# A change to a kernel

A Trainium2 kernel in raw Bass. Each change is traced through the code before it is run; then its result is given, and at the end why.

## The inputs

From the reference program:

~~~python
kernel_name = 'mk_seq_preln_d1_jaxref_r2_b5c8cb'
~~~

The reference program's inputs, by name, type and shape:

~~~text
L0_attn_x: float32 [4, 2048, 512]
L0_attn_conv_w: float32 [512, 1, 4]
L0_attn_conv_b: float32 [512]
L0_attn_Win: float32 [512, 80]
L0_attn_b_in: float32 [80]
L0_attn_Wout: float32 [16, 512]
L0_attn_b_out: float32 [512]
L0_attn_A_log: float32 [16]
L0_ffn_w_router: float32 [512, 64]
L0_ffn_b_router: float32 [64]
L0_ffn_we_gate: float32 [64, 512, 256]
L0_ffn_we_up: float32 [64, 512, 256]
L0_ffn_we_down: float32 [64, 256, 512]
L0_ffn_ws_gate: float32 [512, 256]
L0_ffn_ws_up: float32 [512, 256]
L0_ffn_ws_down: float32 [256, 512]
~~~

## The kernel

This version passes the check below. Parts that the changes do not touch are left out, as marked.

~~~python
from contextlib import ExitStack
import concourse.bass as bass
from concourse import mybir
ALU = mybir.AluOpType
ACT = mybir.ActivationFunctionType
AX = mybir.AxisListType
F32 = mybir.dt.float32
F32R = mybir.dt.float32r
BF16 = mybir.dt.bfloat16
I32 = mybir.dt.int32
U32 = mybir.dt.uint32
P = 128
B, L, D = 4, 2048, 512
T = B * L
DC = D // P
N_STATE, TAPS = 16, 4
PROJ = 3 * N_STATE
E, F, TOPK = 64, 256, 8
# ... lines 19 to 24 left out
ROW = D + E
# ... lines 26 to 28 left out
SUB = 4
# ... lines 30 to 42 left out
def constants(nc, k):
    with ExitStack() as ctx:
# ... lines 45 to 55 left out
        made = ctx.enter_context(nc.semaphore("consts_made"))
        cleared = ctx.enter_context(nc.semaphore("consts_cleared"))
        dve_made = ctx.enter_context(nc.semaphore("consts_dve_made"))
        R = B * N_STATE
        block = ctx.enter_context(nc.Block())
        @block.gpsimd
        def _(pool):
            nc.gpsimd.memset(k.bias_raw[:], 0.0).then_inc(cleared, 1)
# ... lines 64 to 82 left out
        def _(dve):
            nc.vector.memset(k.zeros[:], 0.0).then_inc(dve_made, 1)
            nc.vector.memset(k.wout_raw[:], 0.0).then_inc(dve_made, 1)
# ... lines 86 to 99 left out
            nc.vector.tensor_scalar(is_first[:], block_f[:], 0.0, float((SUB - 1) * L - P), ALU.is_equal, ALU.mult)
# ... lines 101 to 103 left out
            nc.vector.tensor_scalar(step[:], in_group[:], 0.0, float(P - SUB * L), ALU.is_equal, ALU.mult)
            dve.drain()
            nc.vector.scalar_tensor_tensor(out=step[:], in0=step[:], scalar=float(L), in1=is_first[:], op0=ALU.add,
# ... lines 107 to 110 left out
        def _(sp):
            sp.wait_ge(dve_made, 1)
            sp.dma_start(k.router_bias[:], k.b_router.partition_broadcast(P)).then_inc(k.wout_loaded, 16)
            sp.dma_start(k.rows[T:T + P, :], k.zeros[:]).then_inc(k.zeros_stored, 16)
            sp.dma_start(k.out[T:T + P, :], k.zeros[:, 0:D]).then_inc(k.zeros_stored, 16)
def ssm_inputs(nc, k):
    QT = 4
    QL = L // QT
    HB = 64
    with ExitStack() as ctx:
        def sb(name, shape, dt=F32):
            return ctx.enter_context(nc.sbuf_tensor(name, shape, dt))
        def ps(name, shape, dt=F32):
            return ctx.enter_context(nc.psum_tensor(name, shape, dt))
        def sem(name):
            return ctx.enter_context(nc.semaphore("a_" + name))
        x_in = sb("a_x", [P, 2, SUB, D])
# ... lines 128 to 132 left out
        xn = sb("a_xn", [P, SUB, D])
        xT_high = sb("a_xT_high", [P, DC, L + 2], F32R)
# ... lines 135 to 168 left out
        NT = L // P
        H = L // 2
        def keep_last(eng, half, late):
            at, to, first = HB * half, B * N_STATE * late + N_STATE * (B - 1), half + H * late
# ... lines 173 to 175 left out
        def _(sp):
            def load_wout():
                states = B * N_STATE
                for b in range(B):
                    for at in (0, states):
                        sp.dma_start(k.wout_raw[at + N_STATE * b:at + N_STATE * (b + 1), b, :], k.Wout) \
                            .then_inc(k.wout_loaded, 16)
                for at in (states, states + 32):
                    for b in range(B):
                        sp.dma_start(k.bias_raw[at:at + 1, b, :], k.b_out.unsqueeze(0)).then_inc(k.wout_loaded, 16)
# ... lines 186 to 193 left out
            def load_delta(half):
                rows = k.proj[half, 0].rearrange("b n l -> (b n) l")
                for late in range(2):
                    at = B * N_STATE * late
                    sp.dma_start(k.delta_parts[at:at + N_STATE * (B - 1), half, :],
                                 rows[0:N_STATE * (B - 1), H * late:H * late + H]).then_inc(k.delta_loaded, 16)
            peeled(sp, B, batch)
            sp.wait_ge(proj_stored, 96 * (B - 1))
            for half in range(2):
                load_delta(half)
            sp.wait_ge(proj_ready, QT * B - 1)
            for half in range(2):
                keep_last(sp, half, 0)
            sp.wait_ge(proj_ready, QT * B)
            sp.wait_ge(last_set, B)
# ... lines 209 to 211 left out
        def _(pool):
            with pool.Fori(0, B * QT // 2) as n:
# ... lines 214 to 217 left out
        def _(v):
            for x in (xT_high, xT_low):
                for at in (0, L + 1):
                    nc.vector.memset(x[:, :, at:at + 1].bitcast(F32), 0.0).then_inc(edges, 1)
            nc.vector.memset(proj[HB:P, L:L + 1], 0.0).then_inc(edges, 1)
# ... lines 223 to 236 left out
            def keep_low(b, q, s):
# ... lines 238 to 241 left out
                nc.vector.tensor_tensor(xT_low[:, :, at:at + P], turned[s][:], xT_high[:, :, at:at + P].bitcast(F32),
                                        ALU.subtract).then_inc(xT_low_ready, 1)
            def split_weights():
# ... lines 245 to 262 left out
                nc.vector.tensor_tensor(wtap_low[:], wtap[:], wtap_high[:].bitcast(F32), ALU.subtract)
                v.drain().then_inc(w_ready, 1)
            def batch(b):
                for q in range(QT):
                    next_b, next_q = (b, q + 1) if q + 1 < QT else (b + 1, 0)
                    begun = isinstance(b, int) and b == 0 and q == 0
                    more = (not isinstance(next_b, int) or next_b < B) and not begun
# ... lines 270 to 287 left out
            peeled(v, B, batch)
        @block.tensor
        def _(pe):
# ... lines 291 to 329 left out
            peeled(pe, B, batch)
            for part in range(4):
                project(B - 1, QT - 1, part)
        @block.scalar
        def _(act):
# ... lines 335 to 342 left out
            for j, w in enumerate((k.ws_gate, k.ws_up)):
# ... lines 344 to 354 left out
            def keep_high(b, q, s):
# ... lines 356 to 358 left out
                nc.scalar.copy(xT_high[:, :, at:at + P], turned[s][:]).then_inc(xT_high_ready, 1)
# ... lines 360 to 368 left out
            def store(b):
                act.drain()
                nc.scalar.copy(proj[0:PROJ, L - 1:L], b48[:]).then_inc(last_set, 1)
                act.wait_ge(last_set, b + 1)
                last = isinstance(b, int) and b == B - 1
                for j in range(1 if last else 0, 3):
                    for half in range(2):
                        at = HB * half + N_STATE * j
                        act.dma_start(k.proj[half, j, b], proj[at:at + N_STATE, half:L + half]) \
                            .then_inc(k.last_stored if last else proj_stored, 16)
            def batch(b):
                for q in range(QT):
                    last = isinstance(b, int) and b == B - 1 and q == QT - 1
# ... lines 382 to 395 left out
                    if isinstance(b, int) and b == 0 and q == 2:
                        act.wait_ge(k.shared_loaded, 16 * 4)
                        nc.scalar.copy(k.w_gu_high[:], k.w_gu[:])
                    if isinstance(b, int) and b == 0 and q == 3:
                        nc.scalar.copy(k.w_down_high[:], k.w_down[:])
            normalize(0, 0, 0)
            peeled(act, B, batch)
            keep_product(B - 1, QT - 2)
            keep_product(B - 1, QT - 1)
            store(B - 1)
def scan_states(nc, k):
    R = B * N_STATE
    H = L // 2
    with ExitStack() as ctx:
        def sb(name, shape, dt=F32):
            return ctx.enter_context(nc.sbuf_tensor("s_" + name, shape, dt))
        def sem(name):
            return ctx.enter_context(nc.semaphore("s_" + name))
        part = sb("part", [P, 2, 2, H])
        delta = sb("delta", [P, H])
        half_col = sb("half_col", [P, 1])
        minus_one = sb("minus_one", [P, 1])
        carry = sb("carry", [P, 1])
        a_log = sb("a_log", [P, 1])
        e_a = sb("e_a", [P, 1])
        is_big = sb("is_big", [P, 1])
        is_small = sb("is_small", [P, 1])
        a_safe = sb("a_safe", [P, 1])
        neg_e_a = sb("neg_e_a", [P, 1])
        scale_big = sb("scale_big", [P, 1])
        neg_small = sb("neg_small", [P, 1])
        sixth = sb("sixth", [P, 1])
        t0 = sb("t0", [P, H])
        t1 = sb("t1", [P, H])
        t2 = sb("t2", [P, H])
        t3 = sb("t3", [P, H])
        t4 = sb("t4", [P, H])
        a_loaded = sem("a_loaded")
        w_high_ready = sem("w_high_ready")
# ... lines 435 to 440 stand in the diff
        small_ready = sem("small_ready")
        delta_ready = sem("delta_ready")
        bc_ready = sem("bc_ready")
        act_step = sem("act_step")
        log_ready = sem("log_ready")
        softplus_ready = sem("softplus_ready")
        block = ctx.enter_context(nc.Block())
        bm, cm = (part[:, j, 0, :] for j in range(2))
        @block.sync
        def _(sp):
            for at in range(0, P, N_STATE):
                sp.dma_start(a_log[at:at + N_STATE, :], k.A_log.unsqueeze(1)).then_inc(a_loaded, 16)
            def load(j, half, sem):
                rows = k.proj[half, j].rearrange("b n l -> (b n) l")
                for late in range(2):
                    sp.dma_start(part[R * late:R * late + R, j - 1, half, :],
                                 rows[:, H * late:H * late + H]).then_inc(sem, 16)
            sp.wait_ge(k.last_stored, 16 * 4)
            for j in (1, 2):
                for half in range(2):
                    load(j, half, loaded_bc)
            sp.wait_ge(k.zeros_stored, 32)
        @block.gpsimd
# ... lines 464 to 477 stand in the diff
            pool.wait_ge(loaded_bc, 16 * 8)
            for x in range(2):
                nc.gpsimd.tensor_tensor(part[:, x, 0, :], part[:, x, 0, :], part[:, x, 1, :],
# ... lines 481 to 486 stand in the diff
            nc.scalar.activation(t1[:], t0[:], ACT.Sigmoid).then_inc(act_step, 1)
            act.drain()
# ... lines 489 to 497 stand in the diff
            nc.scalar.activation(t2[:], t0[:], ACT.Identity, scale=sixth[:], bias=half_col[:]).then_inc(affine_ready, 1)
            act.drain()
            nc.scalar.activation(t4[:], t1[:], ACT.Identity, scale=2.0, bias=minus_one[:]).then_inc(affine_ready, 1)
            act.wait_ge(product_ready, 1)
            nc.scalar.activation(t2[:], t2[:], ACT.Identity, scale=is_small[:], bias=is_small[:]).then_inc(affine_ready, 1)
            for late in range(2):
                act.wait_ge(states_made, late + 1)
                for copy in range(2):
                    nc.scalar.copy(k.states[0:R, copy, H * late:H * late + H],
# ... lines 507 to 512 stand in the diff
            v.drain()
            nc.vector.tensor_tensor(k.w_gu_low[:], k.w_gu[:], k.w_gu_high[:].bitcast(F32), ALU.subtract)
            nc.vector.tensor_tensor(k.w_down_low[:], k.w_down[:], k.w_down_high[:].bitcast(F32), ALU.subtract)
            v.wait_ge(exp_ready, 1)
            nc.vector.tensor_scalar(is_big[:], e_a[:], A_EPS, None, ALU.is_ge)
            nc.vector.tensor_scalar(is_small[:], e_a[:], A_EPS, None, ALU.is_lt)
            nc.vector.tensor_scalar(neg_e_a[:], e_a[:], -1.0, None, ALU.mult).then_inc(small_ready, 1)
            nc.vector.tensor_scalar(neg_small[:], e_a[:], A_EPS, -1.0, ALU.min, ALU.mult)
            v.drain()
            nc.vector.tensor_tensor(a_safe[:], e_a[:], is_small[:], ALU.max)
            nc.vector.tensor_scalar(sixth[:], neg_small[:], 1.0 / 6.0, None, ALU.mult).then_inc(small_ready, 1)
            v.drain()
            nc.vector.reciprocal(scale_big[:], a_safe[:])
            v.drain()
            nc.vector.tensor_scalar(scale_big[:], scale_big[:], is_big[:], -1.0, ALU.mult, ALU.mult)
            v.wait_ge(log_ready, 2)
            nc.vector.reciprocal(t4[:], t3[:])
            v.drain()
            nc.vector.scalar_tensor_tensor(out=t4[:], in0=t4[:], scalar=-1.0, in1=t1[:], op0=ALU.add, op1=ALU.mult)
            v.drain()
            nc.vector.scalar_tensor_tensor(out=t4[:], in0=t4[:], scalar=-1.0, in1=t2[:], op0=ALU.add, op1=ALU.add)
            v.drain()
            nc.vector.scalar_tensor_tensor(out=t0[:], in0=delta[:], scalar=0.0, in1=t4[:], op0=ALU.max,
                                           op1=ALU.subtract).then_inc(softplus_ready, 1)
            v.drain()
            v.wait_ge(act_step, 2)
            nc.vector.tensor_scalar(t3[:], t1[:], -1.0, 1.0, ALU.mult, ALU.add)
            v.drain()
            nc.vector.reciprocal(t3[:], t3[:])
            v.wait_ge(affine_ready, 1)
            nc.vector.scalar_tensor_tensor(out=t2[:], in0=t2[:], scalar=neg_small[:], in1=t0[:], op0=ALU.mult,
                                           op1=ALU.mult).then_inc(product_ready, 1)
            v.drain()
            v.wait_ge(affine_ready, 2)
            nc.vector.tensor_tensor(t1[:], t1[:], t3[:], ALU.mult)
            nc.vector.scalar_tensor_tensor(out=t4[:], in0=t4[:], scalar=scale_big[:], in1=t3[:], op0=ALU.mult,
                                           op1=ALU.mult)
# ... lines 550 to 556 left out
            nc.vector.tensor_tensor_scan(t2[0:R, :], t1[0:R, :], t4[0:R, :], 0.0, ALU.mult, ALU.add)
            v.drain()
            nc.vector.tensor_copy(carry[R:P, :], t2[0:R, H - 1:H])
            nc.vector.tensor_tensor(t3[0:R, :], cm[0:R], t2[0:R, :], ALU.mult).then_inc(states_made, 1)
            v.drain()
            nc.vector.tensor_tensor_scan(t2[R:P, :], t1[R:P, :], t4[R:P, :], carry[R:P, :], ALU.mult, ALU.add)
            v.drain()
            nc.vector.tensor_tensor(t0[0:R, :], cm[R:P], t2[R:P, :], ALU.mult).then_inc(states_made, 1)
            v.drain()
            for late in range(2):
                cols = slice(H * late, H * late + H)
                v.wait_ge(high_ready, 2 * late + 1)
                nc.vector.tensor_tensor(k.states[R:P, 0, cols], t3[0:R, :] if late == 0 else t0[0:R, :],
                                        k.states[0:R, 0, cols].bitcast(F32), ALU.subtract)
def token_tiles(nc, k):
    G = L // P
    with ExitStack() as ctx:
        def sb(name, shape, dt=F32):
            return ctx.enter_context(nc.sbuf_tensor("t_" + name, shape, dt))
        def ps(name, shape, dt=F32):
            return ctx.enter_context(nc.psum_tensor("t_" + name, shape, dt))
        def sem(name):
            return ctx.enter_context(nc.semaphore("t_" + name))
        x_in = sb("x_in", [P, SUB, D])
        chs = sb("chs", [P, 2, 2, P], F32R)
        x1 = sb("x1", [P, 2, SUB, D])
        stats = sb("stats", [P, SUB, 6])
        moments = sb("moments", [P, SUB, 2])
        var_eps = sb("var_eps", [P, SUB])
        rstd = sb("rstd", [P, SUB])
        shift = sb("shift", [P, SUB])
        xn = sb("xn", [P, 2, SUB, D])
        xT = sb("xT", [P, 2, DC, P])
        xT_high = sb("xT_high", [P, 2, DC, P], F32R)
        xT_low = sb("xT_low", [P, 2, DC, P], F32R)
        sig = sb("sig", [P, 2, F])
        silu = sb("silu", [P, 2, F])
# ... lines 594 to 600 stand in the diff
        lo4 = sb("lo4", [P, SUB, GROUPS, 4])
        hi2 = sb("hi2", [P, SUB, GROUPS, 2])
        mid2 = sb("mid2", [P, SUB, GROUPS, 2])
        lo2 = sb("lo2", [P, SUB, GROUPS, 2])
        hi1 = sb("hi1", [P, SUB, GROUPS])
        mid1 = sb("mid1", [P, SUB, GROUPS])
        lo1 = sb("lo1", [P, SUB, GROUPS])
        gscore = sb("gscore", [P, SUB, GROUPS])
        gsorted = sb("gsorted", [P, SUB, GROUPS])
        g_above = sb("g_above", [P, SUB, GROUPS])
        g_tied = sb("g_tied", [P, SUB, GROUPS])
        n_above = sb("n_above", [P, SUB])
        ones8 = sb("ones8", [P, GROUPS])
        g_rank = sb("g_rank", [P, SUB, GROUPS])
        g_open = sb("g_open", [P, SUB, GROUPS])
        masked = sb("masked", [P, SUB, E])
        top = sb("top", [P, SUB, TOPK])
        struck = sb("struck", [P, SUB, E])
        chosen = sb("chosen", [P, 2, SUB, E], BF16)
        picked = sb("picked", [P, SUB, E])
# ... lines 621 to 627 stand in the diff
        ps_r = ps("ps_r", [P, SUB, E])
        ps_h = ps("ps_h", [P, FC, P])
        ps_gu = [ps(f"ps_gu{i}", [P, 2, F]) for i in range(2)]
        ps_o = ps("ps_o", [P, D])
        ps_count = ps("ps_count", [E, SUB, P])
        first_y = (ps_y[:], ps_o[:], ps_gu[0][:].rearrange("p j f -> p (j f)"), ps_gu[1][:].rearrange("p j f -> p (j f)"))
        x_loaded = [sem(f"x_loaded{i}") for i in range(SUB)]
        chs_ready = sem("chs_ready")
        y_done = sem("y_done")
        x1_made = sem("x1_made")
        var_ready = sem("var_ready")
        rstd_ready = sem("rstd_ready")
        shift_ready = sem("shift_ready")
        normed = sem("normed")
        xn_stored = [sem(f"xn_stored{i}") for i in range(2)]
        xt_done = sem("xt_done")
        xT_ready = sem("xT_ready")
        xT_high_ready = sem("xT_high_ready")
        xT_low_ready = sem("xT_low_ready")
        r_done = sem("r_done")
        scored = sem("scored")
        gu_done = sem("gu_done")
        sig_ready = sem("sig_ready")
        h_made = sem("h_made")
        ht_done = sem("ht_done")
        hT_high_ready = sem("hT_high_ready")
# ... lines 654 to 663 stand in the diff
        ranks_loaded = sem("ranks_loaded")
        block = ctx.enter_context(nc.Block())
        rows = k.rows[0:T, :].rearrange("(b j p) d -> b j p d", j=G, p=P)
        out = k.out[0:T, :].rearrange("(b j p) d -> b j p d", j=G, p=P)
        def walk(eng, step):
            def pair(n, first, last):
                for half in range(2):
                    g = 2 * n + half
                    behind = half if first else 2
                    ahead = 1 - half if last else 2
                    for s in range(SUB):
                        step(g, half, s, behind, ahead)
            pair(0, True, False)
            pair(1, False, False)
            with eng.Fori(2, G // 2 - 1) as n:
                pair(n, False, False)
            pair(G // 2 - 1, False, True)
        @block.sync
        def _(sp):
            def load_x(g, s):
                sp.wait_ge(x1_made, SUB * g + s + 1)
                sp.dma_start(x_in[:, s, :], k.x_blocks[s, g]).then_inc(x_loaded[s], 16)
            def store_xn(g, half, s):
                sp.wait_ge(normed, SUB * g + s + 1)
                sp.dma_start(rows[s, g, :, 0:D], xn[:, half, s, :]).then_inc(xn_stored[half], 16)
            def store_weights(g):
                sp.wait_ge(weights_ready, g + 1)
                for s in range(SUB):
                    sp.dma_start(rows[s, g, :, D:ROW], weights[:, s, :]).then_inc(weights_stored, 16)
            def store_counts(g, half):
                sp.wait_ge(counts_kept, g + 1)
                sp.dma_start(k.counts[bass.ds(SUB * g, SUB)].rearrange("s e t -> e s t"), counts[:, half]) \
                    .then_inc(counts_stored[half], 16)
            def load_ranks(at, to):
                sp.dma_start(k.ranks[at:to, :, 0:P], k.counts[at:to]).then_inc(ranks_loaded, 16)
            def store_out(g, s):
                sp.wait_ge(out_made, SUB * g + s + 2)
                sp.dma_start(out[s, g], y_out[:, s, :]).then_inc(out_stored[s], 16)
            def step(g, half, s, behind, ahead):
                if ahead >= 2:
                    load_x(g + 2, s)
                if ahead >= 1 and s >= 2:
                    for t in (2 * s - 4, 2 * s - 3):
                        store_xn(g + 1, 1 - half, t)
                if s >= 2:
                    store_out(g, s - 2)
                elif behind >= 1:
                    store_out(g - 1, s + 2)
                if s == 0 and behind >= 2:
                    store_weights(g - 2)
                if s == 2 and behind >= 2:
                    store_counts(g - 2, half)
            for g in range(2):
                for s in range(SUB):
                    load_x(g, s)
# ... lines 719 to 741 stand in the diff
            def deviation(g):
                pool.wait_ge(var_ready, g + 1)
                after(pool, normed, SUB * g)
                nc.gpsimd.tensor_tensor(rstd[:], var_eps[:], k.nhalf[:], ALU.pow).then_inc(rstd_ready, 1)
            def weigh(g, half):
                pool.wait_ge(chosen_ready, g + 1)
                after(pool, weights_ready, g)
                nc.gpsimd.tensor_tensor(picked[:], scores[:, half], chosen[:, half], ALU.mult)
                pool.drain()
                nc.gpsimd.tensor_tensor(partial[:], picked[:, :, 0:E // 2], picked[:, :, E // 2:E], ALU.add)
                pool.drain()
                width = E // 4
                while width >= 1:
                    nc.gpsimd.tensor_tensor(partial[:, :, 0:width], partial[:, :, 0:width],
                                            partial[:, :, width:2 * width], ALU.add)
                    pool.drain()
                    width //= 2
                nc.gpsimd.tensor_scalar(total[:], partial[:, :, 0], 1e-20, 1.0 / ROUTED_SCALE, ALU.add, ALU.mult)
                pool.drain()
                nc.gpsimd.tensor_tensor(total[:], total[:], inverse[:], ALU.pow)
                pool.drain()
                after(pool, weights_stored, 16 * SUB * g)
                nc.gpsimd.tensor_tensor(weights[:], picked[:], total[:].unsqueeze(2).to_broadcast([P, SUB, E]),
                                        ALU.mult).then_inc(weights_ready, 1)
            def step(g, half, s, behind, ahead):
                if s == 1 and ahead >= 1:
                    deviation(g + 1)
                if s == SUB - 1 and behind >= 1:
                    weigh(g - 1, 1 - half)
            nc.gpsimd.memset(inverse[:], -1.0)
            pool.drain()
            deviation(0)
            walk(pool, step)
            weigh(G - 1, 1)
        @block.tensor
        def _(pe):
            pe.sem_inc(xt_done, 2 * SUB)
# ... lines 779 to 781 left out
            def ssm_out(g, half, s):
# ... lines 783 to 789 left out
                nc.tensor.matmul(bank[:], chs[:, half, 0, :], k.wout_high[:, s, :], start=True,
                                 stop=False)
                nc.tensor.matmul(bank[:], chs[:, half, 1, :], k.wout_low[:, s, :], start=False,
# ... lines 793 to 801 left out
            def gate_up(g, s, turned):
# ... lines 803 to 805 left out
                for j, (x, w) in enumerate(((xT_high, k.w_gu_high), (xT_high, k.w_gu_low), (xT_low, k.w_gu_high))):
# ... lines 807 to 822 left out
            def down(g, s):
# ... lines 824 to 826 left out
                for j, (x, w) in enumerate(((hT_high, k.w_down_high), (hT_high, k.w_down_low), (hT_low, k.w_down_high))):
# ... lines 828 to 887 left out
            turn_h(G - 1, SUB - 1)
            down(G - 1, SUB - 1)
            count(G - 1, 1)
        @block.scalar
        def _(act):
# ... lines 893 to 896 left out
            def copy_states(g, half):
                after(act, y_done, SUB * (g - 1))
                nc.scalar.copy(chs[:, half], k.states[:, :, bass.ds(P * g, P)].bitcast(F32)).then_inc(chs_ready, 1)
# ... lines 900 to 906 left out
            def keep_x(g, s):
# ... lines 908 to 910 left out
                nc.scalar.copy(xT[:, s % 2], ps_x[:]).then_inc(xT_ready, 1)
                nc.scalar.copy(xT_high[:, s % 2], ps_x[:]).then_inc(xT_high_ready, 1)
# ... lines 913 to 923 left out
            def keep_h(g, s):
# ... lines 925 to 927 left out
                nc.scalar.copy(hT_high[:, s % 2], ps_h[:]).then_inc(hT_high_ready, 1)
            def keep_counts(g, half):
                act.wait_ge(counted, g + 1)
                after(act, counts_stored[half], 8 * (g - half))
                nc.scalar.copy(counts[:, half], ps_count[:]).then_inc(counts_kept, 1)
# ... lines 933 to 962 left out
            keep_h(G - 1, SUB - 1)
            for half in range(2):
                keep_counts(G - 2 + half, half)
        @block.vector
        def _(v):
# ... lines 968 to 992 left out
            def keep_low(g, s):
# ... lines 994 to 996 left out
                nc.vector.tensor_tensor(xT_low[:, s % 2], ps_x[:], xT_high[:, s % 2].bitcast(F32),
                                        ALU.subtract).then_inc(xT_low_ready, 1)
            def keep_h_low(g, s):
# ... lines 1000 to 1002 left out
                nc.vector.tensor_tensor(hT_low[:, s % 2], ps_h[:], hT_high[:, s % 2].bitcast(F32),
                                        ALU.subtract).then_inc(hT_low_ready, 1)
# ... lines 1005 to 1012 left out
            def finish(g, half, s):
                i = SUB * g + s
                v.wait_ge(o_done, i + 3)
                after(v, out_stored[s], 16 * g)
                nc.vector.tensor_tensor(y_out[:, s, :], x1[:, half, s, :], ps_o[:], ALU.add).then_inc(out_made, 1)
# ... lines 1018 to 1120 left out
            keep_h_low(G - 1, SUB - 1)
            open_groups()
            finish(G - 1, 1, SUB - 2)
            choose(G - 1, 1)
            finish(G - 1, 1, SUB - 1)
def tile_table(nc, k):
    Q = TILES // P + 1
    with ExitStack() as ctx:
        def sb(name, shape, dt=F32):
            return ctx.enter_context(nc.sbuf_tensor("q_" + name, shape, dt))
# ... lines 1131 to 1136 left out
        this = sb("this", [P, Q])
        before = sb("before", [P, Q])
        expert = sb("expert", [P, Q])
        order = sb("order", [P, Q])
# ... lines 1141 to 1164 left out
        def ps(name, shape):
            return ctx.enter_context(nc.psum_tensor("q_" + name, shape, F32))
# ... lines 1167 to 1172 left out
        made = ctx.enter_context(nc.semaphore("q_made"))
        stored = ctx.enter_context(nc.semaphore("q_stored"))
        pairs_stored = ctx.enter_context(nc.semaphore("q_pairs_stored"))
        totalled = ctx.enter_context(nc.semaphore("q_totalled"))
        upto_made = ctx.enter_context(nc.semaphore("q_upto_made"))
        upto_turned = ctx.enter_context(nc.semaphore("q_upto_turned"))
        of_tile_made = ctx.enter_context(nc.semaphore("q_of_tile_made"))
        begins_made = ctx.enter_context(nc.semaphore("q_begins_made"))
        spread_out = ctx.enter_context(nc.semaphore("q_spread_out"))
        block = ctx.enter_context(nc.Block())
        @block.vector
        def _(v):
# ... lines 1185 to 1206 left out
            nc.vector.tensor_tensor(begins[:], ends[:], ps_turned[:, 1, 0:1], ALU.subtract)
# ... lines 1208 to 1218 left out
            for q in range(Q):
                for j, (tile, what, of) in enumerate(((this, expert, ones), (this, order, used),
# ... lines 1221 to 1223 left out
            nc.vector.tensor_tensor(order_of[:], order_of[:], used[:], ALU.subtract)
# ... lines 1225 to 1236 left out
            nc.vector.tensor_tensor(first[:], first[:], k.tile_f[:], ALU.subtract)
# ... lines 1238 to 1252 left out
            v.drain().then_inc(made, 1)
            for i, (at, to) in enumerate(((0, 512), (512, TABLE))):
                v.wait_ge(spread_out, 2 * i + 2)
                nc.vector.scalar_tensor_tensor(out=k.begin[:, at:to], in0=k.tile_row[0:NB, at:to], scalar=float(-P),
                                               in1=ps_begin[i][:, 0:to - at], op0=ALU.mult, op1=ALU.add)
                nc.vector.tensor_tensor(k.rank[:, at:to], k.rank_row[:, at:to], ps_first[i][:, 0:to - at], ALU.subtract)
            by_eight = pairs_row[:].rearrange("o (m s) f -> o m s f", s=UNROLL)
            by_four = pairs_row[:].rearrange("o (m s) f -> o m s f", s=SHORT)
            packed_eight = k.packed[:].rearrange("o (m s) -> o m s", s=UNROLL)
            packed_four = k.packed[:].rearrange("o (m s) -> o m s", s=SHORT)
            v.wait_ge(pairs_stored, 32)
            for t in range(UNROLL - 2, 0, -1):
                nc.vector.scalar_tensor_tensor(
                    out=places[:], in0=by_eight[:, :, UNROLL - 1, 0] if t == UNROLL - 2 else places[:],
                    scalar=float(WSLOTS), in1=by_eight[:, :, t, 0], op0=ALU.mult, op1=ALU.add)
                if t >= SHORT:
                    nc.vector.scalar_tensor_tensor(
                        out=experts[:], in0=by_four[:, :, SHORT - 1, 1] if t == UNROLL - 2 else experts[:],
                        scalar=float(E), in1=by_four[:, :, t - SHORT, 1], op0=ALU.mult, op1=ALU.add)
                v.drain()
            nc.vector.scalar_tensor_tensor(out=packed_eight[:, :, 0], in0=places[:], scalar=float(WSLOTS),
                                           in1=by_eight[:, :, 0, 0], op0=ALU.mult, op1=ALU.add)
            nc.vector.tensor_copy(packed_four[:, :, 1], experts[:])
        @block.tensor
        def _(pe):
            totals = k.ranks[:, :, P - 1]
            nc.tensor.matmul(ps_total[:], k.left[:], totals, start=True, stop=True).then_inc(totalled, 1)
            nc.tensor.matmul(ps_base[:], totals, k.ahead[:], start=True, stop=True).then_inc(totalled, 1)
            nc.tensor.matmul(ps_step[:], k.is_ahead[:], totals, start=True, stop=True).then_inc(totalled, 1)
            pe.wait_ge(upto_made, 1)
            nc.tensor.transpose(ps_turned[:, 0, :], upto[:], k.ident[:])
            nc.tensor.transpose(ps_turned[:, 1, :], tiles[:], k.ident[:]).then_inc(upto_turned, 1)
            pe.wait_ge(of_tile_made, 1)
            pe.wait_ge(begins_made, 2)
            for i, (at, to) in enumerate(((0, 512), (512, TABLE))):
                nc.tensor.matmul(ps_begin[i][:, 0:to - at], base[:], of_tile[:, at:to], start=True,
                                 stop=True).then_inc(spread_out, 1)
                nc.tensor.matmul(ps_first[i][:, 0:to - at], begins_row[:], of_tile[:, at:to], start=True,
# ... lines 1291 to 1296 stand in the diff
            sp.wait_ge(pairs_stored, 16)
            sp.dma_start(pairs_row[:], k.pairs.unsqueeze(0)).then_inc(pairs_stored, 16)
            sp.wait_ge(stored, 16)
            sp.dma_start(k.tiles[:], k.table.rearrange("t f -> (t f)").unsqueeze(0)).then_inc(stored, 16)
            sp.wait_ge(stored, 32)
def expert_tiles(nc, k):
    XS, YS = 8, 8
    AHEAD_FIND, AHEAD_IDS, AHEAD_X = 12, 7, 5
    AHEAD_W, WS = 6, 4
    RETIRE = 3
    with ExitStack() as ctx:
        def sb(name, shape, dt=F32):
            return ctx.enter_context(nc.sbuf_tensor("e_" + name, shape, dt))
        def ps(name, shape, dt=F32):
            return ctx.enter_context(nc.psum_tensor("e_" + name, shape, dt))
        def sem(name):
            return ctx.enter_context(nc.semaphore("e_" + name))
        W = 2 * DC * F + FC * D
        DOWN = 2 * DC * F
        w_raw = sb("w_raw", [P, 2, W])
        w_high = sb("w_high", [P, WSLOTS, W], F32R)
        w_low = sb("w_low", [P, WSLOTS, W], F32R)
        x_ids = sb("x_ids", [P, UNROLL], U32)
        y_ids = sb("y_ids", [P, UNROLL], U32)
        x = sb("x", [P, XS, ROW])
        weight = sb("weight", [P, UNROLL])
        xT_high = sb("xT_high", [P, 2, DC, P], F32R)
        xT_low = sb("xT_low", [P, 2, DC, P], F32R)
        silu = sb("silu", [P, 2, F])
        h = sb("h", [P, 2, F])
        hT_high = sb("hT_high", [P, 2, FC, P], F32R)
        hT_low = sb("hT_low", [P, 2, FC, P], F32R)
        y = sb("y", [P, YS, D])
        past = sb("past", [NB, SHORT, P], BF16)
        rest = sb("rest", [P, SHORT])
        below = sb("below", [P, 2, P])
        tokens = sb("tokens", [P, SHORT])
# ... lines 1334 to 1338 left out
        ps_y = [ps(f"ps_y{i}", [P, D]) for i in range(2)]
# ... lines 1340 to 1353 left out
        w_high_ready = [sem(f"w_high_ready{part}") for part in range(2)]
# ... lines 1355 to 1409 left out
        def _(sp):
            words = Words(sp)
            def load_weights(i, s):
# ... lines 1413 to 1415 left out
                after(sp, w_high_ready[0], i - WS + 1)
# ... lines 1417 to 1465 left out
        def _(pe):
# ... lines 1467 to 1475 left out
            def turn_x(i, s):
                pe.wait_ge(gathered[s % XS], 16 // XS * (i - s % XS) + 16)
                after(pe, xT_low_ready, i)
                chunks = x[:, s % XS, 0:D].rearrange("p (q c) -> p c q", c=DC)
# ... lines 1480 to 1485 left out
            def find(i, experts):
                pe.wait_ge(marked, i + SHORT)
                after(pe, picked, i)
                for t, e in enumerate(experts):
# ... lines 1490 to 1568 left out
        def _(act):
            words = Words(act)
            def split_high(i, s, part):
# ... lines 1572 to 1577 left out
                split_weights(act, words, s, lambda half, place: nc.scalar.copy(
                    w_high[:, bass.ds(place, 1), PARTS[part]], w_raw[:, bass.ds(half, 1), PARTS[part]]))
                act.drain().then_inc(w_high_ready[part], 1)
            def keep_x(i, s, slot):
# ... lines 1582 to 1584 left out
                nc.scalar.copy(xT_high[:, s % 2], ps_x[:]).then_inc(xT_high_ready, 1)
                after(act, retired, i - YS + 2)
                nc.scalar.copy(y_ids[:, bass.ds(slot, 1)], tile_ids[:, bass.ds(i, 1)])
                after(act, y_made, i - UNROLL + 1)
                nc.scalar.copy(weight[:, bass.ds(slot, 1)],
                               x[:, bass.ds(slot, 1), bass.ds(e + D, 1)].rearrange("p o d -> p (o d)")) \
# ... lines 1591 to 1595 left out
            def keep_h(i, s):
                act.wait_ge(ht_done, i + 1)
                after(act, y_done, i - 1)
                nc.scalar.copy(hT_high[:, s % 2], ps_h[:]).then_inc(hT_high_ready, 1)
            def take_ids(i, column):
                act.wait_ge(picked, i + 1)
                nc.scalar.copy(x_ids[:, bass.ds(column, 1)], tile_ids[:, bass.ds(i, 1)]).then_inc(ids_ready, 1)
# ... lines 1603 to 1627 left out
        def _(v):
            words = Words(v)
            def split_low(i, s, part):
                v.wait_ge(w_high_ready[part], i + 1)
                v.sem_inc(dve_begun, 1)
                split_weights(v, words, s, lambda half, place: nc.vector.tensor_tensor(
                    w_low[:, bass.ds(place, 1), PARTS[part]], w_raw[:, bass.ds(half, 1), PARTS[part]],
                    w_high[:, bass.ds(place, 1), PARTS[part]].bitcast(F32), ALU.subtract))
                v.drain().then_inc(w_low_ready[part], 1)
            def keep_low(i, s):
                v.wait_ge(xT_high_ready, i + 1)
                after(v, gu_done, i - 1)
                nc.vector.tensor_tensor(xT_low[:, s % 2], ps_x[:], xT_high[:, s % 2].bitcast(F32),
                                        ALU.subtract).then_inc(xT_low_ready, 1)
            def keep_h_low(i, s):
                v.wait_ge(hT_high_ready, i + 1)
                after(v, y_done, i - 1)
                nc.vector.tensor_tensor(hT_low[:, s % 2], ps_h[:], hT_high[:, s % 2].bitcast(F32),
                                        ALU.subtract).then_inc(hT_low_ready, 1)
# ... lines 1647 to 1661 left out
            def pick(i, t):
                v.wait_ge(found, i + t + 2)
                nc.vector.tensor_tensor(rest[:, t:t + 2], k.rank[:, bass.ds(i + t, 2)], ps_find[t // 2][:, :, P],
                                        ALU.subtract)
# ... lines 1666 to 1704 left out
def program(nc, x, conv_w, conv_b, Win, b_in, Wout, b_out, A_log, w_router, b_router,
            we_gate, we_up, we_down, ws_gate, ws_up, ws_down, out):
    with ExitStack() as ctx:
        def sb(name, shape, dt=F32):
            return ctx.enter_context(nc.sbuf_tensor(name, shape, dt))
# ... lines 1710 to 1727 left out
        k.proj = nc.dram_tensor("ssm_proj", [2, PROJ // N_STATE, B, N_STATE, L], F32).ap()
# ... lines 1729 to 1731 left out
        k.table = nc.dram_tensor("tile_table", [(TILES // P + 1) * P, 3], I32).ap()
# ... lines 1733 to 1739 left out
        k.packed = sb("packed", [1, TABLE], I32)
        with ExitStack() as early:
            def sb(name, shape, dt=F32):
                return early.enter_context(nc.sbuf_tensor(name, shape, dt))
            k.tri = sb("tri", [P, P], BF16)
            k.neg_tri = sb("neg_tri", [P, P], BF16)
            k.ahead = sb("ahead_bf", [NB, NB], BF16)
            k.is_ahead = sb("is_ahead", [NB, NB], BF16)
            k.left = sb("left", [NB, P], BF16)
            k.nhalf = sb("nhalf", [P, SUB])
            k.euler = sb("euler", [P, 1])
            k.tile_i = sb("tile_i", [P, TILES // P + 1], I32)
            k.tile_f = sb("tile_f", [P, TILES // P + 1])
            k.tile_row = sb("tile_row", [P, TABLE])
            k.rank_row = sb("rank_row", [P, TABLE])
            k.router_bias = sb("router_bias", [P, E])
            k.shared_rows = sb("shared_rows", [P, DC * (L + 2)], F32R)
            k.states = k.shared_rows[:, 0:2 * L].rearrange("p (c l) -> p c l", c=2)
            k.wout_high, k.wout_low = (k.shared_rows[:, at:at + B * D].rearrange("p (b d) -> p b d", b=B)
                                       for at in (2 * L, 2 * L + B * D))
            k.w_gu_high = sb("w_gu_high", [P, 2, DC, F], F32R)
            k.w_gu_low = sb("w_gu_low", [P, 2, DC, F], F32R)
            k.w_down_high = sb("w_down_high", [P, FC, D], F32R)
            k.w_down_low = sb("w_down_low", [P, FC, D], F32R)
            k.w_r = sb("w_r", [P, DC, E])
            k.wout_loaded = early.enter_context(nc.semaphore("wout_loaded"))
            k.shared_loaded = early.enter_context(nc.semaphore("shared_loaded"))
            k.delta_loaded = early.enter_context(nc.semaphore("delta_loaded"))
            k.last_stored = early.enter_context(nc.semaphore("last_stored"))
            k.delta_parts = k.w_gu_low[:].bitcast(F32).rearrange("p j c f -> p (j c f)").rearrange("p (h l) -> p h l", h=2)
            k.zeros_stored = early.enter_context(nc.semaphore("zeros_stored"))
            with ExitStack() as raw:
                k.zeros, k.wout_raw, k.bias_raw, k.w_gu, k.w_down = (
                    raw.enter_context(nc.sbuf_tensor(name, shape, F32)) for name, shape in
                    (("zeros", [P, ROW]), ("wout_raw", [P, B, D]), ("bias_raw", [P, B, D]),
                     ("w_gu", [P, 2, DC, F]), ("w_down", [P, FC, D])))
                k.proj_rows = raw.enter_context(nc.sbuf_tensor("proj_rows", [P, L + 1], F32))
# ... lines 1777 to 1782 stand in the diff
_INS = ["L0_attn_x", "L0_attn_conv_w", "L0_attn_conv_b", "L0_attn_Win", "L0_attn_b_in", "L0_attn_Wout", "L0_attn_b_out",
        "L0_attn_A_log", "L0_ffn_w_router", "L0_ffn_b_router", "L0_ffn_we_gate", "L0_ffn_we_up", "L0_ffn_we_down",
        "L0_ffn_ws_gate", "L0_ffn_ws_up", "L0_ffn_ws_down"]
def kernel(**inputs):
    import numpy as np
    import concourse.bacc as bacc
    from concourse.bass_utils import run_bass_kernel_spmd
    nc = bacc.Bacc("TRN2", target_bir_lowering=False, num_devices=1)
    arrays, args = {}, []
    for name in _INS:
        a = np.ascontiguousarray(inputs[name])
        arrays["in_" + name] = a
        args.append(nc.dram_tensor("in_" + name, a.shape, mybir.dt.from_np(a.dtype), kind="ExternalInput").ap())
    args.append(nc.dram_tensor("out_0", (T + P, D), F32, kind="ExternalOutput").ap())
    program(nc, *args)
    result = run_bass_kernel_spmd(nc, [arrays], core_ids=[0])
    return result.results[0]["out_0"][:T].reshape(B, L, D)
~~~

## The check

Each version is built for the chip and then run in the instruction-level simulator with its race detector on. The run must end, and the outputs must be finite and agree with the reference within bounds. A version can fail by a data race, a semaphore race, a deadlock, NaN or inf, wrong values, a read of memory that it has not written, or a refusal by the build. The simulator fills memory that was never written with NaN and refuses most reads of bytes that still belong to an earlier tile.

## Change 1, to the kernel above

~~~diff
--- before.py
+++ after.py
@@ -435,6 +435,7 @@
         states_made = sem("states_made")
         high_ready = sem("high_ready")
         affine_ready = sem("affine_ready")
+        bias_high_ready = sem("bias_high_ready")
         product_ready = sem("product_ready")
         loaded_bc = sem("loaded_bc")
         exp_ready = sem("exp_ready")
@@ -464,14 +465,16 @@
         def _(pool):
             nc.gpsimd.memset(half_col[:], 0.5)
             nc.gpsimd.memset(minus_one[:], -1.0)
+            pool.drain()
+            nc.gpsimd.memset(k.states[R:P, 1, :].bitcast(F32), 1.0)
+            pool.drain()
+            pool.wait_ge(w_high_ready, 1)
+            nc.gpsimd.tensor_tensor(k.wout_low[0:R], k.wout_raw[0:R], k.wout_high[0:R].bitcast(F32), ALU.subtract)
+            pool.drain()
             pool.wait_ge(a_loaded, P)
             nc.gpsimd.tensor_tensor(e_a[:], k.euler[:], a_log[:], ALU.pow).then_inc(exp_ready, 1)
             pool.drain()
-            nc.gpsimd.memset(k.states[R:P, 1, :].bitcast(F32), 1.0)
-            pool.drain()
-            pool.wait_ge(w_high_ready, 2)
-            nc.gpsimd.tensor_tensor(k.wout_low[0:R], k.wout_raw[0:R], k.wout_high[0:R].bitcast(F32), ALU.subtract)
-            pool.drain()
+            pool.wait_ge(bias_high_ready, 1)
             nc.gpsimd.tensor_tensor(k.wout_low[R + 32:P], k.bias_raw[R + 32:P], k.wout_low[R + 32:P].bitcast(F32),
                                     ALU.subtract)
             pool.drain()
@@ -481,6 +484,8 @@
                                         ALU.add).then_inc(bc_ready, 1)
         @block.scalar
         def _(act):
+            act.wait_ge(k.wout_loaded, 16 * (4 * B + 1))
+            nc.scalar.copy(k.wout_high[:], k.wout_raw[:]).then_inc(w_high_ready, 1)
             act.wait_ge(delta_ready, 1)
             nc.scalar.activation(t0[:], delta[:], ACT.Abs)
             act.drain()
@@ -489,9 +494,6 @@
             nc.scalar.activation(t2[:], t1[:], ACT.Ln).then_inc(log_ready, 1)
             act.drain()
             nc.scalar.activation(t3[:], t2[:], ACT.Sigmoid).then_inc(log_ready, 1)
-            act.wait_ge(k.wout_loaded, 16 * (4 * B + 1))
-            nc.scalar.copy(k.wout_high[:], k.wout_raw[:]).then_inc(w_high_ready, 1)
-            nc.scalar.copy(k.wout_low[R:P], k.bias_raw[R:P]).then_inc(w_high_ready, 1)
             act.wait_ge(softplus_ready, 1)
             act.wait_ge(small_ready, 2)
             nc.scalar.activation(t1[:], t0[:], ACT.Sigmoid, scale=neg_e_a[:]).then_inc(act_step, 1)
@@ -507,6 +509,8 @@
                                    t3[0:R, :] if late == 0 else t0[0:R, :]).then_inc(high_ready, 1)
         @block.vector
         def _(v):
+            v.wait_ge(k.wout_loaded, 16 * (4 * B + 1))
+            nc.vector.tensor_copy(k.wout_low[R:P], k.bias_raw[R:P]).then_inc(bias_high_ready, 1)
             v.wait_ge(k.delta_loaded, 16 * 8)
             nc.vector.tensor_tensor(delta[:], k.delta_parts[:, 0, :], k.delta_parts[:, 1, :], ALU.add) \
                 .then_inc(delta_ready, 1)
@@ -594,7 +598,7 @@
         h = sb("h", [P, 2, F])
         hT_high = sb("hT_high", [P, 2, FC, P], F32R)
         hT_low = sb("hT_low", [P, 2, FC, P], F32R)
-        y_out = sb("y_out", [P, SUB, D])
+        y_out = k.y_out
         scores = sb("scores", [P, 2, SUB, E])
         biased = sb("biased", [P, SUB, E])
         hi4 = sb("hi4", [P, SUB, GROUPS, 4])
@@ -621,7 +625,7 @@
         partial = sb("partial", [P, SUB, E // 2])
         total = sb("total", [P, SUB])
         inverse = sb("inverse", [P, SUB])
-        weights = sb("weights", [P, SUB, E])
+        weights = k.weights
         counts = sb("counts", [E, 2, SUB, P], BF16)
         ps_y = ps("ps_y", [P, D])
         ps_x = ps("ps_x", [P, DC, P])
@@ -654,10 +658,10 @@
         hT_low_ready = sem("hT_low_ready")
         o_done = sem("o_done")
         out_made = sem("out_made")
-        out_stored = [sem(f"out_stored{i}") for i in range(SUB)]
+        out_stored = k.out_stored
         chosen_ready = sem("chosen_ready")
         weights_ready = sem("weights_ready")
-        weights_stored = sem("weights_stored")
+        weights_stored = k.weights_stored
         counted = sem("counted")
         counts_kept = sem("counts_kept")
         counts_stored = [sem(f"counts_stored{i}") for i in range(2)]
@@ -719,23 +723,20 @@
             for s in range(SUB):
                 store_xn(0, 0, s)
             walk(sp, step)
-            for s in (SUB - 2, SUB - 1):
-                store_out(G - 1, s)
+            store_out(G - 1, SUB - 2)
+            store_weights(G - 2)
             for half in range(2):
                 sp.wait_ge(counts_stored[half], 16 * (G // 2 - 1))
             load_ranks(0, SUB * (G - 2))
-            for half, g in enumerate((G - 2, G - 1)):
-                store_counts(g, half)
+            store_counts(G - 2, 0)
+            store_out(G - 1, SUB - 1)
+            store_counts(G - 1, 1)
             for half in range(2):
                 sp.wait_ge(counts_stored[half], 16 * G // 2)
             load_ranks(SUB * (G - 2), NB)
-            for g in (G - 2, G - 1):
-                store_weights(g)
-            for s in range(SUB):
-                sp.wait_ge(out_stored[s], 16 * G)
+            store_weights(G - 1)
             for half in range(2):
                 sp.wait_ge(xn_stored[half], 16 * SUB * G // 2)
-            sp.wait_ge(weights_stored, 16 * SUB * G)
             sp.wait_ge(ranks_loaded, 32)
         @block.gpsimd
         def _(pool):
@@ -1291,6 +1292,9 @@
                                  stop=True).then_inc(spread_out, 1)
         @block.sync
         def _(sp):
+            for sent in k.out_stored:
+                sp.wait_ge(sent, 16 * (L // P))
+            sp.wait_ge(k.weights_stored, 16 * SUB * (L // P))
             sp.wait_ge(made, 1)
             sp.dma_start(k.pairs.rearrange("(q p) f -> p q f", p=P), pairs[:]).then_inc(pairs_stored, 16)
             sp.dma_start(k.table.rearrange("(q p) f -> p q f", p=P), table[:]).then_inc(stored, 16)
@@ -1777,6 +1781,10 @@
                 constants(nc, k)
                 ssm_inputs(nc, k)
                 scan_states(nc, k)
+            k.out_stored = [early.enter_context(nc.semaphore(f"out_stored{i}")) for i in range(SUB)]
+            k.weights_stored = early.enter_context(nc.semaphore("weights_stored"))
+            k.y_out = sb("y_out", [P, SUB, D])
+            k.weights = sb("weights", [P, SUB, E])
             token_tiles(nc, k)
             tile_table(nc, k)
         expert_tiles(nc, k)
~~~

### Trace

1. The hunks, in order.
 a. `scan_states` gains semaphore `bias_high_ready`.
 b. Pool: the memset of `k.states[R:P, 1, :]` and the subtract into `k.wout_low[0:R]` move before `pow`. The wait becomes `w_high_ready, 1`, and `bias_high_ready, 1` guards the subtract on `[R + 32:P]`.
 c. ACT: the `wout_loaded` wait and `k.wout_high` copy move to the front. The copy into `k.wout_low[R:P]` leaves ACT.
 d. DVE: it waits for `wout_loaded`, then does `tensor_copy` into `k.wout_low[R:P]` with `bias_high_ready`.
 e. `token_tiles`: `y_out`, `weights`, `out_stored` and `weights_stored` become `k.` objects.
 f. SP tail of `token_tiles`: reordered, and the final waits on `out_stored` and `weights_stored` removed.
 g. `tile_table` SP: those waits appear at the front.
 h. `program`: five semaphores and two SBUF tensors are made on `early`, before `token_tiles`.

2. Is the `wout_loaded` count exact? The `router_bias` DMA gives 16. `load_wout` gives B·2 = 8 DMAs for Wout and 2·B = 8 for the bias, so the total is 17·16 = 272 = `16 * (4 * B + 1)`. The wait needs every increment, so no subset can meet it. Two engines waiting on it consume nothing.

3. Can ACT or Pool now read the staging rows too early? ACT reads `wout_raw` after 272. Pool reads `wout_raw[0:R]` and `wout_high[0:R]` after `w_high_ready` 1, which the ACT copy sets on completion, itself after 272. DVE reads `bias_raw[R:P]` after 272. Pool reads `bias_raw[96:128]` and `wout_low[96:128]` after `bias_high_ready` 1. Every edge is a completion increment on the producing instruction.

4. Do the writers of `wout_low` collide? Pool writes partitions 0–63 and DVE 64–127. Pool then rewrites 96–127 in place after DVE. `wout_high` occupies columns 4096–6143 and `wout_low` 6144–8191 of `shared_rows`, whose width is 4·2050 = 8200. The states use columns 0–4095. ACT's write of all 128 partitions of `wout_high` meets none of these. The states memset covers partitions 64–127, copy 1; ACT later writes partitions 0–63 and DVE writes 64–127, copy 0. All are disjoint.

5. Does DVE's earlier write hit `shared_rows` while the previous phase still reads it? Its reads in `ssm_inputs` are in omitted lines. PE's last `project(B - 1, QT - 1, part)` is followed by ACT `keep_product(B - 1, QT - 1)` and `store(B - 1)`, and the Block ends after that. Pool's memset of `half_col`, in SBUF allocated over the phase just freed, opens this block with no wait in both versions, so the block boundary itself must order the engines. DVE's new first instruction leans on the same boundary. The DMAs still in flight there read `proj` or write `delta_parts`, which is `w_gu_low`; neither is in `shared_rows`.

6. Is the DVE copy legal and does it give the same value? Input is F32 SBUF and output F32R SBUF, both starting at partition 64, with one tensor input. DVE already writes F32R results such as `k.w_gu_low`. Pool subtracts the rounded high part read through `bitcast(F32)`, as it did with ACT's result. The Trainium skill does not say how F32R rounds; conversion to the output dtype is a property of the operand, so high plus low should still sum to the bias.

7. Pool order: are `half_col` and `minus_one` still made before ACT uses them? They are drained before `pow`, which sets `exp_ready`. DVE waits for `exp_ready` before `small_ready` 2, which ACT waits for. The chain holds. `a_loaded` is 8 DMAs ·16 = 128 = P.

8. Deadlock in `scan_states`? Pool waits on ACT's `w_high_ready`; ACT's copy waits only on DMAs. Pool's later `bias_high_ready` comes from DVE's first instruction, also behind DMAs only. DVE then waits for `delta_loaded` and ACT for `delta_ready`, set by DVE with no need of Pool. DVE's wait for `exp_ready` needs Pool, which by then needs only `w_high_ready` and `a_loaded`. There is no cycle. `w_high_ready` now totals 1, and its printed wait asks for 1.

9. `token_tiles` SP tail, G = 16. The walk ends with g = 15, which issues `store_weights(13)`, `store_counts(13)`, and `store_out(15,0)` and `(15,1)`. Next `store_out(15, 2)` waits for `out_made` 64. The final store waits for 65, while the 64 `finish` calls give 64. The old tail had the same number, so one further increment lies in omitted lines; `finish(15,2)` then yields 64, consistent.

10. `store_weights(14)` waits for `weights_ready` 15. Pool's `weigh(14, 0)` runs at g = 15, s = 3, behind `chosen_ready` 15 and `weights_stored` 16·4·14 = 896. `store_weights(0..13)` gives 14·64 = 896, all issued. The DVE tail holds only `choose(G - 1, 1)`, so `choose(14)` lies in the walk and needs nothing from the SP tail. No cycle.
 Pool's `weigh(15)` waits for 960, met by `store_weights(14)`, which now precedes the counts. `store_weights(15)` waits for `weights_ready` 16, reached only after `weigh(15)` passed 960, so its increments cannot help that wait.

11. Counts. The first wait is 16·7 = 112 per half: half 0 has g = 0..12 and half 1 has g = 1..13, seven stores each. `load_ranks(0, 56)` reads finished rows. `store_counts(14,0)` waits for `counts_kept` 15. Could that need `store_out(15,3)`, now behind it? ACT's `keep_counts(14)` follows `keep_h(15,3)`, waits for `counted` 15 and 8·14 = 112 of `counts_stored[0]`. PE's `turn_h`, `down` and `count` printed in the tail name no out store; their bodies are omitted. `finish` waits for `out_stored[s]` 16·15 = 240, from stores of g ≤ 14 already issued. So `store_out(15,3)` is needed by nobody before the counts. The final waits are 128 per half, eight stores each, before `load_ranks(56, 64)`; the writes and reads of DRAM rows are disjoint or waited.

12. Removed final waits: what is still in flight at the end of `token_tiles`? DMAs out of `y_out` and `weights`. Both now live on `early`, so `tile_table` cannot reuse their bytes, and their semaphores are not released with `token_tiles`. `counts`, `xn` and `k.ranks` transfers are still waited for.

13. `tile_table` SP waits for 16·(L // P) = 256 on each of four `out_stored`: 16 stores of 16 each. It waits for `weights_stored` 1024 = 16 groups · 64. These are exact totals. They precede its own stores and the block's end, hence the release of `early` and any expert gather of row columns D:ROW or update of `out`. DVE and PE there do not wait on anything SP must do before these waits clear.

14. New allocations: the `sb` in force after `raw` closes is the `early` one. `y_out` (8192 bytes) and `weights` (1024 bytes per partition) may land over freed `raw` space. The last users of that space are the zeros stores, waited by `zeros_stored, 32`, and the projection stores, waited by `last_stored, 64`, both in `scan_states`. In `token_tiles` the total is unchanged. `tile_table` gains 9 KiB; its total cannot be formed, but its printed tensors are small against the `x_in`, `x1` and `xn` of the phase before (8 + 16 + 16 KiB). All bytes are written before use: `finish` writes `y_out` and `weigh` writes `weights`.

15. Weighing: no failure was met. The riskiest new access is the DMA read of `y_out` and `weights` across the phase boundary, closed by `sp.wait_ge(sent, 16 * (L // P))` and the `weights_stored` wait over buffers held by `early`. Second is DVE's early write of `wout_low[R:P]`, closed by the `wout_loaded` wait and the block boundary. The remaining doubt lies in omitted lines. The forecast is a pass.

Verdict before the run: it passes the check (chance of passing: 88 in 100).

### Result

The version passed the check.

## Why change 1 passed

A near version failed with a data race:

~~~text
RaceCondition: Single-core race (core 0)
READ(tile_table) without proper synchronization with prior op WRITE(tile_table) that updates out_stored3 to 272, but this READ only waited on out_stored3 >= 256. Both are SDMA packets (numbered per (queue, engine) ring, over the whole run, in the order their producers registered them): prior is packets on HWDGE queue of SP (qSPDynamicHW) engines 0,1,2,3,4,5,6,7,8,9,10,11,12,13,14,15 (#382 on engine 0); current is packets on HWDGE queue of SP (qSPDynamicHW) engines 0 (#384 on engine 0): the two DMAs spray these bytes over their engines differently (or the simulator does not know which engine mo [cut]
[cut]
~~~

From that version to this one:

~~~diff
--- before.py
+++ after.py
@@ -1293,6 +1293,6 @@
         @block.sync
         def _(sp):
-            for stored in k.out_stored:
-                sp.wait_ge(stored, 16 * (L // P))
+            for sent in k.out_stored:
+                sp.wait_ge(sent, 16 * (L // P))
             sp.wait_ge(k.weights_stored, 16 * SUB * (L // P))
             sp.wait_ge(made, 1)
~~~

The place that could most easily break is the new loop at the front of the `@block.sync` function in `tile_table`. Its later lines use `stored`, the semaphore `q_stored`. The loop variable is called `sent`, so `stored` still means `q_stored`. `sp.wait_ge(stored, 16)` then waits for the `k.table` store before the SP queue reads `k.table` into `k.tiles`.

The near version wrote `for stored in k.out_stored:`. Python then makes `stored` a local name, which after the loop is `out_stored3`, already at 16 · 16 = 256. The table store adds 16 to that semaphore, which is the message's 272. `sp.wait_ge(stored, 16)` is already met, so the read of `tile_table` rests only on the 256 wait that the message names. The closing `sp.wait_ge(stored, 32)` would be empty too.

The deciding rule has two parts. The rebinding comes from the code. That a DMA which reads what an earlier DMA on the same queue writes is unordered after it without a wait that shows the first one's completion comes from the Trainium skill's DMA page, and the message agrees.

The moved waits themselves hold: 256 on each `out_stored` and 1024 on `weights_stored` are the full totals, and `y_out` and `weights` stay allocated on `early`.

On a chip. No chip run of this version is shown, and a pass in the simulator leaves that open.

The trace in hindsight. The forecast was right. Steps 12 and 13 decided it: the buffers outlive `token_tiles`, and the moved waits are full totals. Step 13 never asked whether the new loop variable shadows a name used below it, the fault of the near version.

Step 5 is false in "The DMAs still in flight there read `proj` or write `delta_parts`": the zeros stores and the `wout_raw` and `bias_raw` loads are also waited for only in `scan_states`.

Step 14 is false in "The last users of that space are the zeros stores": compute in `scan_states` later reads `wout_raw`, `bias_raw`, `w_gu` and `w_down`.

Steps 5, 9, 10 and 11 rested partly on left-out lines, and step 6 guessed at F32R rounding; the pass settles these for the simulator alone.

To carry over. When waits are moved into another function as a loop over semaphores, check that the loop variable does not rebind a name that later `then_inc` or `wait_ge` lines in that function use, and recount each moved total.
